# A change to a kernel

A Trainium2 kernel in raw Bass. Each change is traced through the code before it is run; then its result is given, and at the end why.

## The inputs

From the reference program:

~~~python
kernel_name = 'mk_sandwich_d1_jaxref_r8_2f93e9'
_drawn_inputs = setup_inputs
def setup_inputs(seed: int=0):
    np.random.seed(seed)
    _w = jnp.asarray
    def _L0_attn_setup():
        import math
        import jax, jax.numpy as jnp
        import numpy as np
        N_HEAD = 16
        key = jax.random.key(seed)
        k1, k2, k3, k4 = jax.random.split(key, 4)
        B, T, C, R = (4, 256, 128, 64)
        std = 0.02
        return {'hidden_states': jax.random.normal(k1, (B, T, C), dtype=jnp.float32), 'W_basis': jax.random.normal(k2, (R, C), dtype=jnp.float32) * std, 'W_v': jax.random.normal(k3, (C, C), dtype=jnp.float32) * std, 'b_v': jnp.zeros((C,), dtype=jnp.float32), 'W_o': jax.random.normal(k4, (C, C), dtype=jnp.float32) * std, 'b_o': jnp.zeros((C,), dtype=jnp.float32)}
    _L0_attn_in = _L0_attn_setup()
    def _L0_ffn_setup():
        import jax, jax.numpy as jnp
        import numpy as np
        D_IN, D_HID = (128, 512)
        def _ternary(key, shape):
            return jax.random.randint(key, shape, -1, 2).astype(jnp.float32)
        def _tlin(x, w, s):
            return jnp.einsum('bsi,oi->bso', x, w) * s
        key = jax.random.key(seed)
        ks = jax.random.split(key, 12)
        inv = lambda fan: 1.0 / np.sqrt(fan).astype(np.float32)
        return {'x': jax.random.normal(ks[0], (4, 256, D_IN), dtype=jnp.float32), 'w1_w': _ternary(ks[1], (D_HID, D_IN)), 'w1_s': jax.random.uniform(ks[2], (D_HID,), dtype=jnp.float32) * inv(D_IN), 'w2_w': _ternary(ks[3], (D_HID, D_IN)), 'w2_s': jax.random.uniform(ks[4], (D_HID,), dtype=jnp.float32) * inv(D_IN), 'h1_w': _ternary(ks[5], (D_HID, D_HID)), 'h1_s': jax.random.uniform(ks[6], (D_HID,), dtype=jnp.float32) * inv(D_HID), 'h2_w': _ternary(ks[7], (D_HID, D_HID)), 'h2_s': jax.random.uniform(ks[8], (D_HID,), dtype=jnp.float32) * inv(D_HID), 'w3_w': _ternary(ks[9], (D_IN, D_HID)), 'w3_s': jax.random.uniform(ks[10], (D_IN,), dtype=jnp.float32) * inv(D_HID)}
    _L0_ffn_in = _L0_ffn_setup()
    _d = {'L0_attn_hidden_states': _L0_attn_in['hidden_states'], 'L0_attn_W_basis': _L0_attn_in['W_basis'], 'L0_attn_W_v': _L0_attn_in['W_v'], 'L0_attn_b_v': _L0_attn_in['b_v'], 'L0_attn_W_o': _L0_attn_in['W_o'], 'L0_attn_b_o': _L0_attn_in['b_o'], 'L0_ffn_w1_w': _L0_ffn_in['w1_w'], 'L0_ffn_w1_s': _L0_ffn_in['w1_s'], 'L0_ffn_w2_w': _L0_ffn_in['w2_w'], 'L0_ffn_w2_s': _L0_ffn_in['w2_s'], 'L0_ffn_h1_w': _L0_ffn_in['h1_w'], 'L0_ffn_h1_s': _L0_ffn_in['h1_s'], 'L0_ffn_h2_w': _L0_ffn_in['h2_w'], 'L0_ffn_h2_s': _L0_ffn_in['h2_s'], 'L0_ffn_w3_w': _L0_ffn_in['w3_w'], 'L0_ffn_w3_s': _L0_ffn_in['w3_s']}
    _x0 = _d['L0_attn_hidden_states']
    _d['L0_attn_hidden_states'] = jax.random.normal(jax.random.fold_in(jax.random.key(seed), 1), (8, 1024, 128), dtype=_x0.dtype)
    del _x0
    return _d
def setup_inputs(seed=0):
    import zlib
    import numpy as np
    out = dict(_drawn_inputs(seed))
    spreads = {'L0_attn_b_v': (0.0, 0.1), 'L0_attn_b_o': (0.0, 0.1)}
    factors = {}
    for name, (base, spread) in spreads.items():
        noise = np.random.default_rng([zlib.crc32(name.encode()), seed]).standard_normal(out[name].shape)
        drawn = base * np.exp(spread * noise) if base else spread * noise
        out[name] = jnp.asarray(drawn.astype(out[name].dtype))
    for name, factor in factors.items():
        out[name] = (out[name] * factor).astype(out[name].dtype)
    return out
~~~

## The kernel

This version passes the check below. Parts that the changes do not touch are left out, as marked.

~~~python
from contextlib import ExitStack
import concourse.bass as bass
from concourse import mybir
F32 = mybir.dt.float32
F32R = mybir.dt.float32r
BF16 = mybir.dt.bfloat16
I32 = mybir.dt.int32
U32 = mybir.dt.uint32
ALU = mybir.AluOpType
ACT = mybir.ActivationFunctionType
AX_X = mybir.AxisListType.X
P = 128
BANK = 512
EPS = 1e-5
NEG = -3.0e38
def layer_kernel(nc, x, w_basis_dup_t, w_v, w_o_t, b_v, b_o, w_mlp_t, s_mlp, s_down, out):
    T = x.shape[1]
    B = x.shape[0]
    C = x.shape[2]
    R = w_basis_dup_t.shape[1] // 2
    HID = w_mlp_t.shape[1]
    KC = HID // P
    NT = T // P
    HALVES = T // BANK
    G = B * T // BANK
    GT = BANK // P
    SCALE = float(R) ** -0.5
    assert C == P and 2 * R == P and HALVES == 2 and B % 2 == 0
    half_tiles = [range(NT // 2), range(NT // 2, NT)]
    chunks = [(j, q, min(BANK, T - q)) for j in range(NT) for q in range(j * P, T, BANK)]
    NCH = len(chunks)
# ... lines 32 to 36 left out
    NMX = len(max_chunks)
    W1, W2, WH1, WH2, W3 = 0, 1, 2, 2 + KC, 2 + 2 * KC
    WK = W3 + 1
    W_STEP = 3
    w_late = range(W_STEP * (B // 2 - 1), WK)
    assert w_mlp_t.shape[0] == WK * P and KC * C == HID
    with ExitStack() as ctx:
        def sb(name, shape, dt=F32, scope=ctx):
            return scope.enter_context(nc.sbuf_tensor(name, shape, dt))
        def sem(name):
            return ctx.enter_context(nc.semaphore(name))
# ... lines 48 to 109 left out
        with ExitStack() as one:
            ps = lambda name, shape: one.enter_context(nc.psum_tensor(name, shape, F32))
# ... lines 112 to 115 left out
        with ExitStack() as two:
            ps = lambda name, shape: two.enter_context(nc.psum_tensor(name, shape, F32))
# ... lines 118 to 155 left out
        o_done = sem("o_done")
        o_ready = sem("o_ready")
        post_step = sem("post_step")
        post_var = sem("post_var")
        post_ready = sem("post_ready")
        o_ln_ready = sem("o_ln_ready")
        x1_ready = sem("x1_ready")
        both_step = sem("both_step")
# ... lines 164 to 189 left out
            def __init__(self, eng, semaphore, base):
                self.eng, self.sem, self.value = eng, semaphore, base
            def then(self, ins):
                ins.then_inc(self.sem, 1)
                self.value = self.value + 1
                self.eng.wait_ge(self.sem, self.value)
        def aggregate(v, steps, stats, mean, var, d, eps):
            n = C // 2
            v.tensor_tensor(mean, stats[:, :, 1], stats[:, :, 4], ALU.add)
            steps.then(v.tensor_tensor(d, stats[:, :, 1], stats[:, :, 4], ALU.subtract))
            v.tensor_scalar(mean, mean, 0.5, None, ALU.mult)
            v.scalar_tensor_tensor(out=var, in0=stats[:, :, 2], scalar=2 * n * eps,
                                   in1=stats[:, :, 5], op0=ALU.add, op1=ALU.add)
            steps.then(v.scalar_tensor_tensor(out=d, in0=d, scalar=0.25, in1=d, op0=ALU.mult, op1=ALU.mult))
            return v.scalar_tensor_tensor(out=var, in0=var, scalar=0.5 / n, in1=d,
                                          op0=ALU.mult, op1=ALU.add)
        AGGREGATE_STEPS = 2
        x_cols, y_cols = slice(0, GT), slice(GT, 2 * GT)
        LN1_STEPS = 2 + AGGREGATE_STEPS
        POST_STEPS = 1 + AGGREGATE_STEPS + 1
        BOTH_STEPS = 1 + AGGREGATE_STEPS
# ... lines 211 to 213 left out
            xr = x.rearrange("b (t p) c -> b p t c", p=P)
            def load_x(b, b_dram):
                sp.dma_start(x_sb[:, bass.ts(b, NT), :], xr[b_dram]).then_inc(x_loaded, 16)
            load_x(0, 0)
            for dst, src in ((w_basis[:], w_basis_dup_t), (w_v_sb[:], w_v), (w_o_sb[:], w_o_t),
                             (b_v_col[:], b_v), (b_o_bc[:], b_o.to_broadcast([P, C]))):
                sp.dma_start(dst, src).then_inc(w_attn_loaded, 16)
            for b in range(1, B):
                sp.wait_ge(x_loaded, 16 * b)
                load_x(b, b)
                if b == 2:
                    sp.dma_start(w_raw[:], w_mlp_t.rearrange("(k p) n -> p k n", p=P)).then_inc(w_mlp_loaded, 16)
            sp.dma_start(scales[:], s_mlp).then_inc(s_loaded, 16)
            sp.dma_start(s_down_col[:], s_down).then_inc(s_loaded, 16)
            outr = out.rearrange("b (h t p) c -> (b h) p t c", p=P, t=GT)
            with sp.Fori(0, G) as g:
                sp.wait_ge(out_ready, g + 1)
                sp.dma_start(outr[bass.ds(g, 1)].rearrange("g p t c -> (g p) t c"),
                             x_sb[:, bass.ts(g, GT), :]).then_inc(out_stored, 16)
            sp.wait_ge(out_stored, 16 * G)
        @block.gpsimd
        def _(pool):
            st = Steps(pool, pool_step, 0)
            st.then(pool.memset(ident[:], 0.0))
            st.then(pool.affine_select(out=ident[:], in_=ident[:], compare_op=ALU.not_equal, fill=1.0,
                                       base=0, pattern=[[-1, P]], channel_multiplier=1))
            st.then(pool.tensor_copy(ident_bf[:], ident[:]))
            st.then(pool.memset(mask_q[:], 0.0))
            st.then(pool.affine_select(out=mask_q[:], in_=mask_q[:], compare_op=ALU.is_ge, fill=NEG,
                                       base=0, pattern=[[-1, P]], channel_multiplier=1))
            st.then(pool.memset(mask_k[:], 0.0))
            st.then(pool.affine_select(out=mask_k[:], in_=mask_k[:], compare_op=ALU.is_ge, fill=NEG,
                                       base=0, pattern=[[1, P]], channel_multiplier=-1))
            st.then(pool.memset(ones[:], 1.0))
            for p in range(2):
                st.then(pool.memset(values[p][:, :, C:C + 1], 1.0))
                st.then(pool.memset(lat_l1[p][R:R + 1, :].bitcast(F32), 1.0))
            pool.memset(minus_half[:], -0.5).then_inc(consts_ready, 1)
            def copy_hm(b, p):
                for h in range(HALVES):
                    s = slice(h * BANK, (h + 1) * BANK)
                    pool.wait_ge(hi_ready, HALVES * b + h + 1)
                    pool.tensor_tensor(lat_hm[p][0:R, s], lat_hh[p][0:R, s].bitcast(F32),
                                       ones[0:R, 0:1].to_broadcast([R, BANK]),
                                       ALU.mult).then_inc(hm_ready, 1)
            def rstd1(b):
                pool.wait_ge(ln1_var, b + 1)
                pool.tensor_tensor(ln_rstd[:], ln_var[:], minus_half[:], ALU.pow).then_inc(ln1_rstd, 1)
            def rstd_post(b):
                pool.wait_ge(post_var, b + 1)
                pool.tensor_tensor(post_rstd[:], post_v[:], minus_half[:], ALU.pow).then_inc(post_ready, 1)
            def add_x1(b):
                pool.wait_ge(o_ln_ready, b + 1)
                xs = x_sb[:, bass.ts(b, NT), :]
                pool.tensor_tensor(xs, xs, o_ln[:], ALU.add).then_inc(x1_ready, 1)
            def rstd_both(n, cols=slice(None)):
                pool.wait_ge(both_var, n + 1)
                pool.tensor_tensor(ln_rstd[:, cols], ln_var[:, cols], minus_half[:, cols],
                                   ALU.pow).then_inc(both_ready, 1)
            def lo_weights(k):
                pool.wait_ge(w_hi_ready, k + 1)
                w = bass.ds(k, 1)
                pool.tensor_tensor(w_lo[:, w], w_raw[:, w], w_hi[:, w].bitcast(F32),
                                   ALU.subtract).then_inc(w_lo_ready, 1)
            pool.wait_ge(consts_ready, 1)
            rstd1(0)
            rstd1(1)
            copy_hm(0, 0)
            def step(b, p, weights=(), first=False, last=False):
                if not first:
                    rstd_post(b - 1)
                copy_hm(b + 1, 1 - p)
                for k in weights:
                    lo_weights(k)
                if last:
                    rstd_both(0)
                else:
                    rstd1(b + 2)
                if not first:
                    add_x1(b - 1)
            step(0, 0, [0, 1], first=True)
            step(1, 1, [2])
            with pool.Fori(1, B // 2 - 1) as i:
                step(2 * i, 0, [W_STEP * i, W_STEP * i + 1])
                step(2 * i + 1, 1, [W_STEP * i + 2])
            step(B - 2, 0, w_late, last=True)
            rstd_post(B - 2)
            add_x1(B - 2)
            def add_y(g):
                pool.wait_ge(y_ln_ready, g + 1)
                xs = x_sb[:, bass.ts(g, GT), :]
                pool.tensor_tensor(xs, xs, y_ln[:], ALU.add).then_inc(out_ready, 1)
            rstd_both(1, x_cols)
            rstd_post(B - 1)
            rstd_both(2, x_cols)
            add_x1(B - 1)
            with pool.Fori(2, G - 2) as g:
                rstd_both(g + 1)
                add_y(g - 2)
            for g in range(G - 2, G + 2):
                rstd_both(g + 1, y_cols)
                add_y(g - 2)
        @block.scalar
        def _(act):
            def normalise(b, h, halves=1):
                if h == 0:
                    act.wait_ge(ln1_ready, b + 1)
                for t in half_tiles[h]:
                    ins = act.activation(xn[:, t, :], x_sb[:, bass.ds(b * NT + t, 1), :],
                                         ACT.Identity, bias=ln_bias[:, t:t + 1], scale=ln_rstd[:, t:t + 1])
                ins.then_inc(xn_ready, halves)
            def copy_xt(b):
                for h in range(HALVES):
                    act.wait_ge(t_done, HALVES * b + h + 1)
                    act.copy(xt[:, h * BANK:(h + 1) * BANK], ps_prep[:, h, :]).then_inc(xt_ready, 1)
            def round_lat(b, p, h):
                act.wait_ge(lat_done, HALVES * b + h + 1)
                act.copy(lat_hh[p][:, h * BANK:(h + 1) * BANK], ps_prep[:, h, :]).then_inc(hi_ready, 1)
            def exp(b, j):
                for n, (jj, q, width) in enumerate(chunks):
                    if jj == j:
                        act.wait_ge(scores_done, NCH * b + n + 1)
                        at = probs_at[j] + q - j * P
                        act.activation(probs[:, at:at + width], ps_s[:, n % 2, 0:width], ACT.Exp,
                                       scale=SCALE).then_inc(probs_ready, 1)
            def copy_o(b, p, t):
                act.wait_ge(o_done, NT * b + t + 1)
                act.copy(o_sb[p][:, t, :], ps_o[:, t % 2, 0:C + 1]).then_inc(o_ready, 1)
            def copy_max_row(b, p, bank):
                for h in range(HALVES):
                    act.wait_ge(max_row_done, HALVES * b + h + 1)
                    act.mul(lat_hm[p][R:R + 1, h * BANK:(h + 1) * BANK], bank[R:R + 1, h, :],
                            -1.0).then_inc(max_row_ready, 1)
            def hi_weights(k):
                act.wait_ge(w_mlp_loaded, 16)
                w = bass.ds(k, 1)
                act.copy(w_hi[:, w], w_raw[:, w]).then_inc(w_hi_ready, 1)
            def round_xt(g):
                act.wait_ge(t2_done, g + 1)
                act.copy(xt_hi[:, 0, :], ps_t[:].rearrange("p t c -> p (t c)")).then_inc(xt2_hi_ready, 1)
            def step(b, p, first=False, prep=True, norm=True, weights=()):
                if prep and not first:
                    copy_xt(b + 1)
                exp(b, 0)
                if prep and not first:
                    round_lat(b + 1, 1 - p, 0)
                exp(b, 1)
                if prep and not first:
                    round_lat(b + 1, 1 - p, 1)
                exp(b, 2)
                copy_o(b, p, 0)
                exp(b, 3)
                copy_o(b, p, 1)
                if not prep:
                    round_xt(0)
                for k in weights:
                    hi_weights(k)
                copy_o(b, p, 2)
                exp(b, 4)
                copy_o(b, p, 3)
                exp(b, 5)
                if norm:
                    normalise(b + 2, 0)
                copy_o(b, p, 4)
                exp(b, 6)
                if norm:
                    normalise(b + 2, 1)
                if prep:
                    copy_o(b, p, 5)
                exp(b, 7)
                if prep:
                    copy_o(b, p, 6)
                    copy_max_row(b + 1, 1 - p, ps_prep)
                    copy_o(b, p, 7)
            normalise(0, 0, HALVES)
            copy_xt(0)
            round_lat(0, 0, 0)
            round_lat(0, 0, 1)
            normalise(1, 0)
            normalise(1, 1)
            copy_xt(1)
            round_lat(1, 1, 0)
            round_lat(1, 1, 1)
            copy_max_row(0, 0, ps_o)
            step(0, 0, first=True, weights=[0, 1])
            step(1, 1, weights=[2])
            with act.Fori(1, B // 2 - 1) as i:
                step(2 * i, 0, weights=[W_STEP * i, W_STEP * i + 1])
                step(2 * i + 1, 1, weights=[W_STEP * i + 2])
            step(B - 2, 0, norm=False, weights=w_late)
            step(B - 1, 1, prep=False, norm=False)
            def silu(g, c):
                act.wait_ge(g_done, KC * g + c + 1)
                act.activation(gate[:, c % 2, :], ps_g[:, c % 2, :], ACT.Silu,
                               scale=scales[:, 0, c:c + 1]).then_inc(gate_ready, 1)
            def hi_h1(g, c):
                act.wait_ge(gated, KC * g + c + 1)
                act.copy(h1_hi[:, c, :], h1_full[:, c, :]).then_inc(h1_hi_ready, 1)
            def gelu2(g, c):
                act.wait_ge(h2_done, KC * g + c + 1)
                if c >= 2:
                    act.wait_ge(h2_ready, KC * g + c - 1)
                act.activation(h2_full[:, c % 2, :], ps_h[:, c % 2, :], ACT.Gelu,
                               scale=scales[:, 2, c:c + 1]).then_inc(h2_act, 1)
            def hi_h2(g, c):
                act.wait_ge(h2_act, KC * g + c + 1)
                act.copy(h2_hi[:, c, :], h2_full[:, c % 2, :]).then_inc(h2_hi_ready, 1)
            def gelu3(g, c):
                act.wait_ge(h3_done, KC * g + c + 1)
                if c >= 2:
                    act.wait_ge(h3_ready, KC * g + c - 1)
                act.activation(h3_full[:, c % 2, :], ps_h[:, c % 2, :], ACT.Gelu,
                               scale=scales[:, 3, c:c + 1]).then_inc(h3_act, 1)
            def hi_h3(g, c):
                act.wait_ge(h3_act, KC * g + c + 1)
                act.copy(h3_hi[:, c, :], h3_full[:, c % 2, :]).then_inc(h3_hi_ready, 1)
            def scale_y(g):
                act.wait_ge(y_done, g + 1)
                act.activation(yt[:], ps_y[:].rearrange("p t n -> p (t n)"), ACT.Copy,
                               scale=s_down_col[:, 0:1]).then_inc(yt_ready, 1)
            def mlp_step(g, has_t=True, has_3=True, has_y=True, last_o=False):
                silu(g, 0)
                silu(g, 1)
                if last_o:
                    copy_o(B - 1, 1, NT - 3)
                if has_3:
                    hi_h2(g - 1, KC - 1)
                if has_y:
                    scale_y(g - 2)
                hi_h1(g, 0)
                silu(g, 2)
                hi_h1(g, 1)
                silu(g, 3)
                hi_h1(g, 2)
                if last_o:
                    copy_o(B - 1, 1, NT - 2)
                if has_3:
                    gelu3(g - 1, 0)
                hi_h1(g, 3)
                if last_o:
                    copy_o(B - 1, 1, NT - 1)
                if has_3:
                    gelu3(g - 1, 1)
                    hi_h3(g - 1, 0)
                if has_t:
                    round_xt(g + 1)
                if has_3:
                    hi_h3(g - 1, 1)
                    for c in range(2, KC):
                        gelu3(g - 1, c)
                        hi_h3(g - 1, c)
                for c in range(KC):
                    gelu2(g, c)
                    if c < KC - 1:
                        hi_h2(g, c)
            act.wait_ge(s_loaded, 32)
            mlp_step(0, has_3=False, has_y=False, last_o=True)
            mlp_step(1, has_y=False)
            with act.Fori(2, G - 1) as g:
                mlp_step(g)
            mlp_step(G - 1, has_t=False)
            hi_h2(G - 1, KC - 1)
            scale_y(G - 2)
            for c in range(KC):
                gelu3(G - 1, c)
                hi_h3(G - 1, c)
            scale_y(G - 1)
        @block.vector
        def _(v):
            def setup():
                v.wait_ge(w_attn_loaded, 80)
                v.tensor_copy(b_v_bc[:], b_v_col[:].to_broadcast([P, P])).then_inc(setup_dve, 1)
                v.wait_ge(setup_pe, 1)
                v.tensor_copy(w_vo[:], ps_prep[:, 0, 0:P]).then_inc(setup_dve, 1)
                v.wait_ge(setup_pe, 2)
                v.tensor_tensor(b_vo_bc[:], ps_prep[:, 1, 0:P], b_o_bc[:], ALU.add).then_inc(setup_dve, 1)
            def ln1_stats(b, half):
                if half == 0:
                    v.wait_ge(x_loaded, 16 * (b + 1))
                for t in half_tiles[half]:
                    ins = v.bn_stats(bn[:, t, :], x_sb[:, bass.ds(b * NT + t, 1), :])
                ins.then_inc(ln1_step, 1)
            def ln1_variance(b):
                v.wait_ge(ln1_step, LN1_STEPS * b + 2)
                aggregate(v, Steps(v, ln1_step, LN1_STEPS * b + 2), bn[:], ln_mean[:], ln_var[:],
                          ln_t[:], EPS).then_inc(ln1_var, 1)
            def ln1_scale(b):
                v.wait_ge(ln1_rstd, b + 1)
                v.scalar_tensor_tensor(out=ln_bias[:], in0=ln_mean[:], scalar=-1.0, in1=ln_rstd[:],
                                       op0=ALU.mult, op1=ALU.mult).then_inc(ln1_ready, 1)
            def lo_lat(b, p):
                for h in range(HALVES):
                    s = slice(h * BANK, (h + 1) * BANK)
                    v.wait_ge(hi_ready, HALVES * b + h + 1)
                    v.tensor_copy(lat_hl[p][0:R, s], lat_hh[p][0:R, s])
                    v.tensor_tensor(lat_hl[p][R:P, s], ps_prep[R:P, h, :],
                                    lat_hh[p][R:P, s].bitcast(F32), ALU.subtract)
                    v.tensor_tensor(lat_l1[p][0:R, s], ps_prep[0:R, h, :],
                                    lat_hh[p][0:R, s].bitcast(F32), ALU.subtract).then_inc(lo_ready, 1)
            def bias_values(b, p, h):
                v.wait_ge(val_done, HALVES * b + h + 1)
                n = BANK // P
                v.tensor_tensor(values[p][:, h * n:(h + 1) * n, 0:C],
                                ps_prep[:, h, :].rearrange("p (t c) -> p t c", c=C),
                                b_vo_bc[:].unsqueeze(1).to_broadcast([P, n, C]),
                                ALU.add).then_inc(val_ready, 1)
            def take_max(b, n):
                t, k, width = max_chunks[n]
                v.wait_ge(max_scores_done, NMX * b + n + 1)
                v.reduce_max(row_max[:, k // BANK, t:t + 1], ps_max[:, n % 2, 0:width],
                             AX_X).then_inc(max_ready, 1)
            def join_max(b):
                v.wait_ge(max_ready, NMX * (b + 1))
                two = slice(BANK // P, NT)
                v.tensor_tensor(row_max[:, 0, two], row_max[:, 0, two], row_max[:, 1, two],
                                ALU.max).then_inc(max_joined, 1)
            def post_stats(b, p, tiles):
                for t in tiles:
                    v.wait_ge(o_ready, NT * b + t + 1)
                    ins = v.bn_stats(post_bn[:, t, :], o_sb[p][:, t, 0:C])
                return ins
            def post_variance(b, p, ins):
                st = Steps(v, post_step, POST_STEPS * b)
                st.then(ins)
                r = o_sb[p][:, :, C]
                v.scalar_tensor_tensor(out=post_r2[:], in0=r, scalar=EPS, in1=r,
                                       op0=ALU.mult, op1=ALU.mult)
                st.then(aggregate(v, st, post_bn[:], post_mean[:], post_v[:], post_t[:], 0.0))
                v.tensor_tensor(post_v[:], post_v[:], post_r2[:], ALU.add).then_inc(post_var, 1)
            def post_normalise(b, p, tiles):
                for t in tiles:
                    ins = v.tensor_scalar(o_ln[:, t, :], o_sb[p][:, t, 0:C], post_mean[:, t:t + 1],
                                          post_rstd[:, t:t + 1], ALU.subtract, ALU.mult)
                if tiles[-1] == NT - 1:
                    ins.then_inc(o_ln_ready, 1)
            def prep_step(b, p, first=False, last=False):
                if last:
                    stats = (x1_stats(0, 0), x1_stats(1, GT))[1]
                else:
                    ln1_stats(b + 2, 0)
                    ln1_stats(b + 2, 1)
                if not first:
                    post_variance(b - 1, 1 - p, post_stats(b - 1, 1 - p, range(NT - 2, NT)))
                lo_lat(b + 1, 1 - p)
                take_max(b + 1, 0)
                take_max(b + 1, 1)
                bias_values(b + 1, 1 - p, 0)
                bias_values(b + 1, 1 - p, 1)
                take_max(b + 1, 2)
                take_max(b + 1, 3)
                if last:
                    both_variance(0, stats)
                else:
                    ln1_variance(b + 2)
                take_max(b + 1, 4)
                if not first:
                    v.wait_ge(post_ready, b)
                    post_normalise(b - 1, 1 - p, half_tiles[0])
                take_max(b + 1, 5)
                if not last:
                    ln1_scale(b + 2)
                take_max(b + 1, 6)
                post_stats(b, p, range(0, 3))
                for n in range(7, 10):
                    take_max(b + 1, n)
                post_stats(b, p, range(3, 5))
                for n in range(10, NMX):
                    take_max(b + 1, n)
                join_max(b + 1)
                if not first:
                    post_normalise(b - 1, 1 - p, half_tiles[1])
                post_stats(b, p, range(5, NT - 2))
            def x1_stats(g, first):
                for t in range(GT):
                    ins = v.bn_stats(bn[:, first + t, :], x_sb[:, bass.ds(g * GT + t, 1), :])
                return ins
            def both_variance(n, ins, cols=slice(None)):
                st = Steps(v, both_step, BOTH_STEPS * n)
                st.then(ins)
                aggregate(v, st, bn[:, cols], ln_mean[:, cols], ln_var[:, cols], ln_t[:, cols],
                          EPS).then_inc(both_var, 1)
            def normalise_x1(g, first=0):
                for t in range(GT):
                    a = first + t
                    ins = v.tensor_scalar(xn2[:, t, :], x_sb[:, bass.ds(g * GT + t, 1), :],
                                          ln_mean[:, a:a + 1], ln_rstd[:, a:a + 1],
                                          ALU.subtract, ALU.mult)
                ins.then_inc(xn2_ready, 1)
            def lo_xt(g):
                v.wait_ge(xt2_hi_ready, g + 1)
                v.tensor_tensor(xt_lo[:, 0, :], ps_t[:].rearrange("p t c -> p (t c)"),
                                xt_hi[:, 0, :].bitcast(F32), ALU.subtract).then_inc(xt2_ready, 1)
            def gate_h1(g, c):
                v.wait_ge(gate_ready, KC * g + c + 1)
                v.wait_ge(u_done, KC * g + c + 1)
                v.scalar_tensor_tensor(out=h1_full[:, c, :], in0=ps_u[:, c % 2, :],
                                       scalar=scales[:, 1, c:c + 1], in1=gate[:, c % 2, :],
                                       op0=ALU.mult, op1=ALU.mult).then_inc(gated, 1)
            def lo_h1(g, c):
                v.wait_ge(h1_hi_ready, KC * g + c + 1)
                v.tensor_tensor(h1_lo[:, c, :], h1_full[:, c, :], h1_hi[:, c, :].bitcast(F32),
                                ALU.subtract).then_inc(h1_ready, 1)
            def lo_h2(g, c):
                v.wait_ge(h2_hi_ready, KC * g + c + 1)
                v.tensor_tensor(h2_lo[:, c, :], h2_full[:, c % 2, :], h2_hi[:, c, :].bitcast(F32),
                                ALU.subtract).then_inc(h2_ready, 1)
            def lo_h3(g, c):
                v.wait_ge(h3_hi_ready, KC * g + c + 1)
                v.tensor_tensor(h3_lo[:, c, :], h3_full[:, c % 2, :], h3_hi[:, c, :].bitcast(F32),
                                ALU.subtract).then_inc(h3_ready, 1)
            def y_stats(g):
                v.wait_ge(y_back, g + 1)
                for t in range(GT):
                    ins = v.bn_stats(bn[:, GT + t, :], ps_y[:, t, :])
                return ins
            def normalise_y(g, first=False):
                if not first:
                    v.wait_ge(out_ready, g)
                for t in range(GT):
                    a = GT + t
                    ins = v.tensor_scalar(y_ln[:, t, :], ps_y[:, t, :], ln_mean[:, a:a + 1],
                                          ln_rstd[:, a:a + 1], ALU.subtract, ALU.mult)
                ins.then_inc(y_ln_ready, 1)
            def mlp_step(g, has_x=True, has_t=True, has_3=True, has_y=True, first_y=False,
                         wait_x1=False, post=()):
                gate_h1(g, 0)
                gate_h1(g, 1)
                if has_3:
                    lo_h2(g - 1, KC - 1)
                lo_h1(g, 0)
                gate_h1(g, 2)
                lo_h1(g, 1)
                gate_h1(g, 3)
                if has_3 and has_x:
                    if wait_x1:
                        v.wait_ge(x1_ready, B)
                    ins = x1_stats(g + 2, 0)
                lo_h1(g, 2)
                if has_y:
                    ins = y_stats(g - 2)
                if not has_3:
                    lo_h1(g, 3)
                    ins = x1_stats(g + 2, 0)
                cols = slice(None) if has_x and has_y else x_cols if has_x else y_cols
                both_variance(g + 1, ins, cols)
                if has_3:
                    lo_h1(g, 3)
                    lo_h3(g - 1, 0)
                if has_t:
                    lo_xt(g + 1)
                if has_3:
                    lo_h3(g - 1, 1)
                v.wait_ge(both_ready, g + 2)
                if has_y:
                    normalise_y(g - 2, first_y)
                if has_3:
                    lo_h3(g - 1, 2)
                if has_x:
                    normalise_x1(g + 2)
                if has_3:
                    lo_h3(g - 1, 3)
                for c in range(KC - 1):
                    lo_h2(g, c)
                    if c < len(post):
                        post[c]()
            ln1_stats(0, 0)
            ln1_stats(0, 1)
            ln1_variance(0)
            setup()
            ln1_scale(0)
            for t in half_tiles[1]:
                ins = v.tensor_scalar(xn[:, t, :], x_sb[:, t, :], ln_mean[:, t:t + 1],
                                      ln_rstd[:, t:t + 1], ALU.subtract, ALU.mult)
            ins.then_inc(xn_dve_ready, 1)
            v.wait_ge(xn_ready, HALVES)
            ln1_stats(1, 0)
            ln1_stats(1, 1)
            ln1_variance(1)
            lo_lat(0, 0)
            for n in range(NMX):
                take_max(0, n)
                if n == 0:
                    ln1_scale(1)
                if n == 3:
                    bias_values(0, 0, 0)
                if n == 4:
                    bias_values(0, 0, 1)
            join_max(0)
            prep_step(0, 0, first=True)
            prep_step(1, 1)
            with v.Fori(1, B // 2 - 1) as i:
                for p in range(2):
                    prep_step(2 * i + p, p)
            prep_step(B - 2, 0, last=True)
            post_variance(B - 2, 0, post_stats(B - 2, 0, range(NT - 2, NT)))
            v.wait_ge(both_ready, 1)
            normalise_x1(0, 0)
            v.wait_ge(w_lo_ready, WK)
            v.tensor_reduce(lo_max[:], w_lo[:].rearrange("p k n -> p (k n)").bitcast(U32),
                            AX_X, ALU.max).then_inc(flag_step, 1)
            v.wait_ge(flag_step, 2)
            v.tensor_scalar(lo_flag[:], ps_prep[0:1, 1, 0:1], 0.0, None,
                            ALU.is_gt).then_inc(flag_step, 1)
            lo_xt(0)
            normalise_x1(1, GT)
            v.wait_ge(post_ready, B - 1)
            post_normalise(B - 2, 0, range(NT))
            v.wait_ge(s_loaded, 32)
            last = B - 1
            mlp_step(0, has_3=False, has_y=False,
                     post=[lambda: post_stats(last, 1, half_tiles[0]),
                           lambda: post_variance(last, 1, post_stats(last, 1, half_tiles[1]))])
            v.wait_ge(post_ready, B)
            mlp_step(1, has_y=False, post=[lambda: post_normalise(last, 1, half_tiles[0]),
                                           lambda: post_normalise(last, 1, half_tiles[1])])
            mlp_step(2, first_y=True, wait_x1=True)
            with v.Fori(3, G - 2) as g:
                mlp_step(g)
            mlp_step(G - 2, has_x=False)
            mlp_step(G - 1, has_x=False, has_t=False)
            lo_h2(G - 1, KC - 1)
            both_variance(G + 1, y_stats(G - 2), y_cols)
# ... lines 736 to 745 left out
        def _(pe):
            pe.wait_ge(consts_ready, 1)
            pe.wait_ge(w_attn_loaded, 80)
            pe.matmul(ps_prep[:, 0, 0:P], w_v_sb[:], w_o_sb[:], start=True, stop=True).then_inc(setup_pe, 1)
            pe.wait_ge(setup_dve, 1)
            pe.matmul(ps_prep[:, 1, 0:P], b_v_bc[:], w_o_sb[:], start=True, stop=True).then_inc(setup_pe, 1)
            pe.wait_ge(setup_dve, 3)
            def transpose_x(b, h):
                pe.wait_ge(xn_ready, HALVES * b + h + 1)
                for t in half_tiles[h]:
                    c = t * P - h * BANK
                    ins = pe.transpose(ps_prep[:, h, c:c + P], xn[:, t, :], ident[:])
                ins.then_inc(t_done, 1)
            def latents(b, h):
                pe.wait_ge(xt_ready, HALVES * b + h + 1)
                pe.matmul(ps_prep[:, h, :], w_basis[:], xt[:, h * BANK:(h + 1) * BANK],
                          start=True, stop=True).then_inc(lat_done, 1)
            def make_values(b, h):
                pe.wait_ge(lo_ready, HALVES * b + h + 1)
                for t in half_tiles[h]:
                    c = t * P - h * BANK
                    ins = pe.matmul(ps_prep[:, h, c:c + P], xt[:, t * P:(t + 1) * P], w_vo[:],
                                    start=True, stop=True)
                ins.then_inc(val_done, 1)
            def max_scores(b, p, n):
# ... lines 771 to 780 left out
                ins = pe.matmul(ps_max[:, n % 2, 0:width], lat_hh[p][:, t * P:end],
                                lat_hl[p][:, k:k + width], start=True, stop=not own)
                if own:
                    ins = pe.matmul(ps_max[:, n % 2, width - P:width], ident_bf[:], mask_q[:],
                                    start=False, stop=True)
                ins.then_inc(max_scores_done, 1)
            def lay_max(b, bank):
                pe.wait_ge(max_joined, b + 1)
                pe.wait_ge(val_ready, HALVES * (b + 1))
                for t in range(NT):
                    h, c = divmod(t * P, BANK)
                    ins = pe.matmul(bank[R:R + 1, h, c:c + P], row_max[:, 0, t:t + 1], ident[:],
                                    start=True, stop=True)
                    if c + P == BANK:
                        ins.then_inc(max_row_done, 1)
            def scores(b, p, j):
# ... lines 797 to 799 left out
                for n, (jj, q, width) in enumerate(chunks):
# ... lines 801 to 806 left out
                    pe.matmul(ps_s[:, n % 2, 0:width], lat_hh[p][:, k], lat_hl[p][:, q:q + width],
                              start=True, stop=False)
                    ins = pe.matmul(ps_s[:, n % 2, 0:width], lat_l1[p][:, k], lat_hm[p][:, q:q + width],
                                    start=False, stop=not own)
                    if own:
                        ins = pe.matmul(ps_s[:, n % 2, 0:P], ident_bf[:], mask_k[:], start=False, stop=True)
                    ins.then_inc(scores_done, 1)
            def attend(b, p, t):
                pe.wait_ge(probs_ready, NCH * b + chunks_to[t])
                if t >= 2:
                    pe.wait_ge(o_ready, NT * b + t - 1)
                for j in range(t + 1):
                    at = probs_at[j] + (t - j) * P
                    ins = pe.matmul(ps_o[:, t % 2, 0:C + 1], probs[:, at:at + P], values[p][:, j, :],
                                    start=(j == 0), stop=(j == t))
                ins.then_inc(o_done, 1)
            def prep_step(b, p, first=False):
                def maxima(*ns):
                    for n in ns:
                        max_scores(b + 1, 1 - p, n)
                if not first:
                    pe.wait_ge(max_row_ready, HALVES * (b + 1))
                    transpose_x(b + 1, 0)
                    transpose_x(b + 1, 1)
                scores(b, p, 0)
                if not first:
                    latents(b + 1, 0)
                scores(b, p, 1)
                if not first:
                    latents(b + 1, 1)
                scores(b, p, 2)
# ... lines 838 to 876 left out
            lay_max(0, ps_o)
            prep_step(0, 0, first=True)
            prep_step(1, 1)
            with pe.Fori(1, B // 2 - 1) as i:
# ... lines 881 to 883 left out
            def transpose_x1(g):
                pe.wait_ge(xn2_ready, g + 1)
                for t in range(GT):
                    ins = pe.transpose(ps_t[:, t, :], xn2[:, t, :], ident[:])
                ins.then_inc(t2_done, 1)
# ... lines 889 to 891 left out
            for t in range(NT - 3):
# ... lines 893 to 896 left out
                if t == NT - 4:
                    pe.wait_ge(flag_step, 1)
                    pe.matmul(ps_prep[0:1, 1, 0:1], lo_max[:], ones[:, 0:1], start=True,
                              stop=True).then_inc(flag_step, 1)
            scores(last, 1, NT - 1)
            pe.wait_ge(flag_step, 3)
            any_lo = pe.value_load(lo_flag[0:1, 0:1], min_val=0, max_val=1)
            def product(bank, weights, hi, lo, general, ready=None, before=0):
                for k, (chunk, cols) in enumerate(weights):
                    if ready is not None:
                        pe.wait_ge(ready, before + k + 1)
                    passes = [(w_hi, hi), (w_hi, lo)] + ([(w_lo, hi)] if general else [])
                    for n, (w, h) in enumerate(passes):
                        ins = pe.matmul(bank, w[:, chunk, cols], h[:, k, :], start=(k == 0 and n == 0),
                                        stop=(k == len(weights) - 1 and n == len(passes) - 1))
                return ins
            def columns(c):
                return slice(c * P, (c + 1) * P)
            def up(g, c, general):
                if c == 0:
                    pe.wait_ge(xt2_ready, g + 1)
                if c >= 2:
                    pe.wait_ge(gated, KC * g + c - 1)
                product(ps_g[:, c % 2, :], [(W1, columns(c))], xt_hi, xt_lo, general).then_inc(g_done, 1)
                product(ps_u[:, c % 2, :], [(W2, columns(c))], xt_hi, xt_lo, general).then_inc(u_done, 1)
            def hidden2(g, general, first=False):
                pe.wait_ge(h1_ready, KC * (g + 1))
                for c in range(KC):
                    if first and c < 2:
                        pe.wait_ge(o_ready, NT * B - 1 + c)
                    if c >= 2:
                        pe.wait_ge(h2_act, KC * g + c - 1)
                    elif not first:
                        pe.wait_ge(h3_act, KC * g + c - 1)
                    product(ps_h[:, c % 2, :], [(WH1 + k, columns(c)) for k in range(KC)], h1_hi, h1_lo,
                            general).then_inc(h2_done, 1)
            def hidden3(g, c, general):
                if c == 0:
                    pe.wait_ge(h2_ready, KC * (g + 1))
                if c >= 2:
                    pe.wait_ge(h3_act, KC * g + c - 1)
                product(ps_h[:, c % 2, :], [(WH2 + k, columns(c)) for k in range(KC)], h2_hi, h2_lo,
                        general).then_inc(h3_done, 1)
            def down(g, general, first=False):
                if not first:
                    pe.wait_ge(y_ln_ready, g)
                product(ps_y[:].rearrange("p t n -> p (t n)"), [(W3, columns(k)) for k in range(KC)],
                        h3_hi, h3_lo, general, h3_ready, KC * g).then_inc(y_done, 1)
            def transpose_y(g):
                pe.wait_ge(yt_ready, g + 1)
                for t in range(GT):
                    ins = pe.transpose(ps_y[:, t, :], yt[:, t * P:(t + 1) * P], ident[:])
                ins.then_inc(y_back, 1)
            def mlp_step(g, general, has_t=True, has_3=True, has_y=True, first=False):
                if first:
                    pe.wait_ge(probs_ready, NCH * B)
# ... lines 953 to 969 left out
                if has_3:
                    down(g - 1, general, not has_y)
            def mlp(general):
                mlp_step(0, general, has_3=False, has_y=False, first=True)
                mlp_step(1, general, has_y=False)
                with pe.Fori(2, G - 1) as g:
                    mlp_step(g, general)
                mlp_step(G - 1, general, has_t=False)
                for c in range(KC):
                    hidden3(G - 1, c, general)
                    if c == 0:
                        transpose_y(G - 2)
                down(G - 1, general)
                transpose_y(G - 1)
            with pe.If(any_lo):
                mlp(True)
            with pe.Else():
                mlp(False)
def kernel(**inputs):
    import numpy as np
# ... lines 990 to 992 left out
    def a(name):
        return np.asarray(inputs[name])
# ... lines 995 to 1007 left out
    }
    nc = bacc.Bacc("TRN2", target_bir_lowering=False, num_devices=1)
    arrays, args = {}, []
    for name, value in in_map.items():
        value = np.ascontiguousarray(value)
        arrays[name + "_dram"] = value
        args.append(nc.dram_tensor(name + "_dram", value.shape, mb.dt.from_np(value.dtype),
                                   kind="ExternalInput").ap())
    x = in_map["x"]
    args.append(nc.dram_tensor("out_dram", x.shape, mb.dt.from_np(x.dtype), kind="ExternalOutput").ap())
# ... lines 1018 to 1021 left out
~~~

## The check

Each version is built for the chip and then run in the instruction-level simulator with its race detector on. The run must end, and the outputs must be finite and agree with the reference within bounds. A version can fail by a data race, a semaphore race, a deadlock, NaN or inf, wrong values, a read of memory that it has not written, or a refusal by the build. The simulator fills memory that was never written with NaN and refuses most reads of bytes that still belong to an earlier tile.

## Change 1, to the kernel above

~~~diff
--- before.py
+++ after.py
@@ -566,13 +566,10 @@
                 else:
                     ln1_variance(b + 2)
                 take_max(b + 1, 4)
-                if not first:
-                    v.wait_ge(post_ready, b)
-                    post_normalise(b - 1, 1 - p, half_tiles[0])
                 take_max(b + 1, 5)
+                take_max(b + 1, 6)
                 if not last:
                     ln1_scale(b + 2)
-                take_max(b + 1, 6)
                 post_stats(b, p, range(0, 3))
                 for n in range(7, 10):
                     take_max(b + 1, n)
@@ -581,7 +578,8 @@
                     take_max(b + 1, n)
                 join_max(b + 1)
                 if not first:
-                    post_normalise(b - 1, 1 - p, half_tiles[1])
+                    v.wait_ge(post_ready, b)
+                    post_normalise(b - 1, 1 - p, range(NT))
                 post_stats(b, p, range(5, NT - 2))
             def x1_stats(g, first):
                 for t in range(GT):
~~~

### Trace

1. Hunk by hunk.
- Hunk 1, vector `prep_step`: removes `wait_ge(post_ready, b)` and the half-0 `post_normalise(b-1, 1-p)` from between `take_max` 4 and 5. It touches `o_sb[1-p]`, `o_ln`, `post_mean`, `post_rstd`.
- Hunk 1 also moves `take_max(b+1, 6)` ahead of `ln1_scale(b+2)` (`ps_max`, `row_max`, `ln_bias`, `ln1_ready`).
- Hunk 2: after `join_max(b+1)`, one wait on `post_ready` and `post_normalise` over `range(NT)`.

2. Sizes: T=1024, NT=8, B=8, G=16. `half_tiles` are 0..3 and 4..7. `chunks` has 2+2+2+2+1+1+1+1 = 12 entries.

3. Does the semaphore count of `o_ln_ready` survive? `if tiles[-1] == NT - 1` is true for `range(NT)`, giving one increment per batch. The old half-0 call gave none and the half-1 call gave one. The count is unchanged.

4. Can `o_ln` be overwritten while Pool still reads batch b-2? Pool runs `add_x1(b-2)` in step b-1, then `rstd_post(b-1)` in step b. Its `tensor_tensor` on `xs` and its `pow` are elementwise on the same partitions, so each core keeps its own order. The vector wait `post_ready >= b` still precedes the first write of `o_ln`. Closed by that moved wait.

5. Do the new `post_stats(b, p, range(0, 3))` writes hit live data? They write `post_bn`, while the delayed normalise reads `post_mean` and `post_rstd`. The last `post_bn` reads lie in `aggregate`, followed by a `steps.then` wait on a later vector instruction. The queue is strict FIFO, and that wait covers them. `post_mean` is rewritten only in the next `post_variance`, after the normalise, whose steps wait before that first rewrite; `post_rstd` is rewritten by Pool's `rstd_post`, behind the `post_var` of that `post_variance`. No value is lost.

6. Can `take_max` 6 before `ln1_scale` deadlock? ACT `normalise(b+2, 0)` waits `ln1_ready` after `exp(b, 5)`, so the PE must issue maximum 6 without needing `exp(b, 6)` or `copy_o(b, p, 4)`. `scores(b, 7)` is n=11 on two `ps_s` slots, so its slot was last used by n=9, j=5. `attend` 6 would need both later ACT results. The place of maximum 6 in the PE's `prep_step` is left out, so a cycle is possible but not shown.

7. Who overwrites `o_sb[1-p]` after the delayed read? ACT `copy_o(b+1, 1-p, t)` does, and it waits only for `o_done`. Before the change, the half-0 reads preceded `join_max(b+1)`. The path was then `max_joined` → `lay_max` → `max_row_done` → `copy_max_row` → ACT's next step, so tiles 0..3 were safe. Now those reads follow `join_max(b+1)` and that path no longer carries them.

8. Middle trip, b=3: vector reads `o_sb[0]` of batch 2 after `join_max(4)`. ACT in step 4 runs `copy_xt(5)`, `exp(4,0..2)`, two `round_lat(5)`, then `copy_o(4, 0, 0)` into `o_sb[0][:, 0, :]`. `attend(4, 0, 0)` waits only for `probs_ready`. Its inputs come from `lo_ready`, `val_ready` and `max_joined` of batch 4, all signalled before the delayed reads. A wait on `lo_ready` of batch 5 ahead of `attend` 0 would order it, but the PE order there is left out. ACT's `normalise(b+2, 0)` wait on `ln1_ready` comes only before `copy_o` 4, so it covers tiles 4..7, the half that already stood after `join_max`.

9. Last trip, b=B-2=6: vector reads `o_sb[1]` of batch 5 after `join_max(7)`, then signals nothing ACT uses until `normalise_x1(0, 0)` increments `xn2_ready`. ACT `step(B-1, 1, prep=False, norm=False)` runs `exp` 0..2, `copy_o(7, 1, 0)`, `exp` 3, `copy_o(7, 1, 1)`, and only then `round_xt(0)`, which waits `t2_done`, hence `xn2_ready`. No latents or maxima of a further batch exist to carry an order from vector. Tiles 2 onward are covered by `round_xt(0)`. Tiles 0 and 1 are covered only if the PE issues `transpose_x1(0)` before their `attend`; those lines are left out. ACT's own order places that result after both copies.

10. Would the other semaphore out of the delayed block help? `o_ln_ready` releases `add_x1(5)` on Pool, which increments `x1_ready`; the printed reader is the vector's own `wait_ge(x1_ready, B)`. It does not reach ACT.

11. Weighing: values, counts and `o_ln` hold. The moved maximum is a smaller deadlock risk resting on unseen lines. The strongest fault is the write-after-read on `o_sb[.][:, 0:2, :]` between vector `post_normalise` and ACT `copy_o` two batches later, with no printed semaphore between them, most exposed at B-1. The forecast is a data race.

Verdict before the run: it fails with a data race (chance of passing: 12 in 100).

### Result

The version failed with a data race.

~~~text
RaceCondition: Single-core race (core 0)
WRITE(o_sb0) without proper synchronization with prior op READ(o_sb0) which is DVE instruction #152, but this WRITE is only synchronized with DVE instructions through #151.
Prior Instruction I-1498 : DVE TensorScalarPtr wait:S[post_ready]>=1 out=[dt.float32@o_ln_set:[[1024, 128], [1, 128]]] in=[dt.float32@o_sb0_set:[[1032, 128], [1, 128]], dt.float32@post_mean_set:[[8, 128], [1, 1]], dt.float32@post_rstd_set:[[8, 128], [1, 1]]] op0=AluOpType.subtract reverse0=False op1=AluOpType.mult reverse1=False apply_transpose=False is_tensor_scalar_addr=False is_scalar_tensor_tensor=False is_tensor_tensor_scan=False negate_second_output=False 
Current Instruction I-551 : ACT TensorCopy wait:S[o_done]>=R[Activation_tmp_548] out=[dt.float32@o_sb0_set:[[1032, 128], [1, 129]]] in=[dt.float32@ps_o_set:[[1024, 128], [1, 129]]]  update:S[o_ready]++1
~~~

## Trying a fix

Steps 7 and 8 found this. DVE #152, with `post_ready>=1`, is the first tile of `post_normalise(0, 0, range(NT))`; #151 before it is `join_max(2)`. ACT's write is `copy_o(2, 0, 0)`. The merged reads must precede `join_max`, whose order already reaches ACT, as in step 7.

~~~diff
--- before.py
+++ after.py
@@ -577,8 +577,8 @@
                 for n in range(10, NMX):
                     take_max(b + 1, n)
-                join_max(b + 1)
                 if not first:
                     v.wait_ge(post_ready, b)
                     post_normalise(b - 1, 1 - p, range(NT))
+                join_max(b + 1)
                 post_stats(b, p, range(5, NT - 2))
             def x1_stats(g, first):
~~~

`max_joined` now follows all eight reads, so the path through `lay_max` and `copy_max_row` orders every later `copy_o`, tiles 0 and 1 of the last batch included. Counts stay equal. The added dependency of `join_max` on `post_ready` closes no cycle: Pool needs only `post_var(b-1)`, signalled early in the same step. ACT reached batch 2, which speaks against a deadlock from moving maximum 6. Left-out PE lines keep some risk. Chance of passing: 92 in 100.

The patched version passed the check.

The pass confirms that `join_max` after all eight reads closes the race. The patch cures the fault; the version was not run on a chip. It keeps the merged call, and half 1 now also stands before `max_joined`. The try's "must precede `join_max`" is too strict: any wait that orders ACT's `copy_o` after the reads would close the race too, if it closed no cycle. The forecast's "Pool needs only `post_var(b-1)`" is false: in Pool's order `rstd_post(b-1)` also follows `add_x1(b-2)`, whose `o_ln_ready` the previous vector step signals, so no cycle arises.

## Why change 1 failed

The rule comes from the code and the Trainium skill's architecture page: engines are ordered only by semaphores, and unsynchronised access to the same memory is a real hazard. In the passing kernel the half-0 call stood before `join_max(b + 1)`, which protected tiles 0 to 3. A late DVE on a chip could read batch 2 in place of batch 0 (not run).

The trace in hindsight. Steps 7 and 8 decided it, and they hold. Step 11's "most exposed at B-1" was a guess: the reported read is of batch 0. The result settles step 8's doubt for that pair: no PE wait ordered it. The failing run stopped before step 9's last trip. Step 6's deadlock risk did not appear: the patched version keeps `take_max(b + 1, 6)` ahead of `ln1_scale(b + 2)` and ended.

To carry over. When a read of a double-buffered tile moves past the instruction whose semaphore increment the next writer indirectly depends on, follow that path to the writer and check that some wait still proves the read done before the buffer is reused.
